# A change to a kernel

A Trainium2 kernel in raw Bass. Each change is traced through the code before it is run; then its result is given, and at the end why.

## The inputs

From the reference program:

~~~python
kernel_name = 'mk_adaln_d1_jaxref_r4_50fd78'
~~~

The reference program's inputs, by name, type and shape:

~~~text
L0_attn_x: float32 [8, 1024, 256]
L0_attn_W_q: float32 [256, 256]
L0_attn_W_k: float32 [256, 256]
L0_attn_W_v: float32 [256, 256]
L0_attn_W_o: float32 [256, 256]
L0_attn_W_down_kv: float32 [256, 64]
L0_attn_W_up_k: float32 [64, 256]
L0_attn_W_up_v: float32 [64, 256]
L0_ffn_w_gate: float32 [704, 256]
L0_ffn_w_up: float32 [704, 256]
L0_ffn_w_down: float32 [256, 704]
L0_c: float32 [8, 256]
L0_wmod: float32 [256, 1536]
~~~

## The kernel

This version passes the check below. Parts that the changes do not touch are left out, as marked.

~~~python
from contextlib import ExitStack
import concourse.bass as bass
from concourse import mybir
F32 = mybir.dt.float32
BF16 = mybir.dt.bfloat16
U32 = mybir.dt.uint32
ALU = mybir.AluOpType
ACT = mybir.ActivationFunctionType
AX = mybir.AxisListType
P = 128
B, S, D = 8, 1024, 256
H, HD, DL = 16, 16, 64
FF = 704
FP4_BLOCK = 16
EPS = 1e-5
DC = D // P
TILES = S // P
HALF = 512
UH = 4
UNITS = H // UH
TERMS = 6
KROWS = TERMS * HD
# ... lines 23 to 25 left out
VW = 32
ROWS = KROWS + 3
# ... lines 28 to 31 left out
GU = 2 * FF
GC = GU // P
def held(eng, value):
    return value if isinstance(value, int) else eng.compute_val(value)
def setup_stage(nc, ctx, t, keep):
    st = ctx.enter_context(ExitStack())
    def sb(name, shape, dt):
        return st.enter_context(nc.sbuf_tensor(name, shape, dt))
    def sem(name):
        return st.enter_context(nc.semaphore(name))
# ... lines 42 to 111 left out
def project_stage(nc, ctx, t, keep):
    st = ctx.enter_context(ExitStack())
    TH = HALF // P
    BLOCKS = 8
    RING = 8
    def sb(name, shape, dt):
        return st.enter_context(nc.sbuf_tensor(name, shape, dt))
    def sem(name):
        return st.enter_context(nc.semaphore(name))
# ... lines 121 to 133 left out
    v_out = [sb(f"v_out{i}", [P, TH, H, VW], F32) for i in range(2)]
    xt_ps = st.enter_context(nc.psum_tensor("xt_ps", [P, DC, HALF], F32))
    q_ps = st.enter_context(nc.psum_tensor("q_ps", [P, DC, HALF], F32))
    lat_ps = st.enter_context(nc.psum_tensor("lat_ps", [P, HALF], F32))
    v_ps = st.enter_context(nc.psum_tensor("v_ps", [P, HALF], F32))
    k_ps = st.enter_context(nc.psum_tensor("k_ps", [P, DC, HALF], F32))
    rows_loaded, v_preset, toeplitz_loaded = sem("rows_loaded"), sem("v_preset"), sem("toeplitz_loaded")
# ... lines 141 to 156 left out
    def _(sp):
# ... lines 158 to 176 left out
        def steps(b):
            for hf in range(2):
                if later(b, hf, 2):
                    load_x(*later(b, hf, 2))
# ... lines 181 to 187 stand in the diff
        sp.dma_start(keep["toeplitz"][:], t["toeplitz"]).then_inc(toeplitz_loaded, 16)
        load_stack(sp, t, keep["first_low"][0], Q_TERMS, 0, 0, Q_LOW, keep["first_low_loaded"])
        load_stack(sp, t, keep["first_low"][1], K_TERMS, 0, 0, K_LOW, keep["first_low_loaded"])
# ... lines 191 to 197 left out
    def _(dve):
# ... lines 199 to 202 left out
        def statistics(b, hf):
# ... lines 204 to 207 left out
            count = held(dve, TH * (h + 1))
# ... lines 209 to 214 left out
        def normalise(b, hf):
            h = 2 * b + hf
            dve.wait_ge(rstd_ready, h + 1)
            for i in range(TH):
                op = nc.vector.tensor_scalar(xhat[hf][:, i, :], x_in[hf][:, i, :], mean_var[:, i, 0:1],
                                             rstd[:, i:i + 1], ALU.subtract, ALU.mult)
                op.then_inc(xhat_ready, 1)
            dve.wait_ge(xhat_ready, TH * (h + 1))
            dve.sem_inc(x_free, 1)
# ... lines 224 to 246 left out
        def steps(b):
            for hf in range(2):
                if later(b, hf, 1):
                    normalise(*later(b, hf, 1))
                splits(b, hf)
# ... lines 252 to 269 stand in the diff
        def low_parts(b, hf):
            for n in range(BLOCKS):
# ... lines 272 to 274 left out
                nc.gpsimd.tensor_tensor(parts[:, n % RING, 2, :], rest[:, n % RING, :], parts[:, n % RING, 1, :],
                                        ALU.subtract).then_inc(low_ready, 1)
                if n == BLOCKS // 2 - 1 and later(b, hf, 2):
# ... lines 278 to 284 stand in the diff
        low_parts(B - 1, 1)
    @block.tensor
    def _(pe):
        def turn(b, hf):
# ... lines 289 to 310 left out
        def project_kv(b, hf):
# ... lines 312 to 317 left out
            for i in range(TH):
                at = (v_ps, lat_ps)[i // 2][:, i % 2 * D:(i % 2 + 1) * D]
# ... lines 320 to 322 left out
        def steps(b):
            for hf in range(2):
                project_q(b, hf)
                latent(b, hf)
                if later(b, hf, 1):
# ... lines 328 to 334 stand in the diff
    def _(act):
        for i in range(RING):
            act.sem_inc(parts_free[i], 16)
# ... lines 338 to 344 stand in the diff
            count = held(act, h + 1)
# ... lines 346 to 352 stand in the diff
                                     scale=keep["mod_cols"][:, bass.ds(n_mod + at, 1)]).then_inc(h_ready, 1)
        def copy_latent(b, hf):
            h = 2 * b + hf
            act.wait_ge(lat_ready, h + 1)
            nc.scalar.activation(lat_t[hf][:], lat_ps[0:DL, :], ACT.Copy).then_inc(lat_copied, 1)
# ... lines 358 to 372 left out
        def middle(b, hf, n):
            act.wait_ge(rest_ready, BLOCKS * (2 * b + hf) + n + 1)
            nc.scalar.activation(parts[:, n % RING, 1, :], rest[:, n % RING, :], ACT.Copy).then_inc(middle_ready, 1)
        def steps(b):
            for hf in range(2):
                for n in range(BLOCKS + 1):
# ... lines 379 to 385 left out
                        modulate(*later(b, hf, 1))
# ... lines 387 to 393 stand in the diff
def load_stack(sp, t, dst, terms, b, u, version, loaded):
    for n, part in enumerate(terms):
        sp.dma_start(dst[n * HD:(n + 1) * HD],
                     t["splits"][b, version, part, u * UH * HD:(u + 1) * UH * HD, :].rearrange(
                         "(h d) s -> d h s", d=HD)).then_inc(loaded, 16)
def attend_stage(nc, ctx, t, w):
    st = ctx.enter_context(ExitStack())
    STEPS = 16
    MAX_TILES = UH * TILES
    PER_STEP = MAX_TILES // STEPS
    AHEAD = MAX_TILES // 2
    DIAG = 4
# ... lines 406 to 460 stand in the diff
            eng.wait_ge(done, per_unit * unit + i - 1)
    def is_diagonal(g):
        return g % TILES // DIAG == g // TILES
    def diagonals_before(unit, g):
# ... lines 465 to 470 stand in the diff
            return None
        first = (g * PER_STEP + AHEAD) % MAX_TILES
# ... lines 473 to 535 stand in the diff
        full = FF // P
        for dst, src in ((w["wdn"][:], t["w_down"].rearrange("(k p) n -> p k n", p=P)),
                         (w["wgu"][:, 0:full, :], t["w_gate"][0:full * P, :].rearrange("(k p) n -> p k n", p=P)),
                         (w["wgu"][0:LAST_I, full, :], t["w_gate"][full * P:FF, :]),
                         (w["wgu"][LAST_I:P, full, :], t["w_up"][0:P - LAST_I, :]),
                         (w["wgu"][:, full + 1:GC, :], t["w_up"][P - LAST_I:FF, :].rearrange("(k p) n -> p k n", p=P))):
# ... lines 542 to 591 stand in the diff
        def max_tile(b, u, i, half):
# ... lines 593 to 598 left out
            mm = pe.matmul(max_ps[:, i % 2, half * HALF:(half + 1) * HALF], low[0][u][0:KROWS, h, qb * P:(qb + 1) * P],
                           low[1][u][0:KROWS, h, half * HALF:(half + 1) * HALF], start=True, stop=True)
            if half == 1:
# ... lines 602 to 611 stand in the diff
            if g == 0 and h == 0:
                pe.wait_ge(up_loaded[u % 2], 16 * 2 * TERMS * (2 * b + u // 2 + 1))
                pe.wait_ge(max_rows_loaded, 16 * 6 * (unit + 1))
            q0, q1 = hf * HALF, (hf + 1) * HALF
            turn = max(q0, min(kb * P, q1))
            ks = slice(kb * P, (kb + 1) * P)
            bank_was_free(pe, exp_done, unit, SCORE_TILES, i)
            if turn > q0:
# ... lines 620 to 655 stand in the diff
            unit = UNITS * b + u
            for g in range(STEPS):
                ahead = tiles_of(b, u, g, last)
                for h, halves in enumerate(((0,), (1, 2), (3,), ())):
                    scores(b, u, g, h)
# ... lines 661 to 668 stand in the diff
                    turn_maxima(unit + 1)
        def max_tiles(u, n):
            for i in range(n):
# ... lines 672 to 684 stand in the diff
            unit_steps(B - 1, u, False, u == UNITS - 1)
        for g in range(STEPS - LAG, STEPS):
            values(B - 1, UNITS - 1, g)
# ... lines 688 to 723 stand in the diff
        nc.vector.tensor_copy(ident_bf[:], w["ident"][:]).then_inc(ident_ready, 1)
        dve.wait_ge(const_loaded, 16)
        def maxima(b, u, i):
            at = S - P - i % TILES * P
            count = held(dve, MAX_TILES * (UNITS * b + u) + i + 1)
            dve.wait_ge(const_loaded, 16)
            dve.wait_ge(max_scores_ready, count)
            nc.vector.tensor_tensor_reduce(unread[:, i % 2, :], max_ps[:, i % 2, :], toeplitz[:, at:at + S],
                                           1.0, -3.0e38, ALU.mult, ALU.max,
                                           row_max[:, u % 2, i:i + 1]).then_inc(maxima_done, 1)
        def split_maxima(b, u, part):
            unit, whole = UNITS * b + u, row_max[:, u % 2]
            if part == 0:
                dve.wait_ge(maxima_done, MAX_TILES * (unit + 1))
                nc.vector.tensor_copy(max_parts[:, 0, :], whole).then_inc(max_parts_ready, 1)
            elif part == 1:
                dve.wait_ge(max_parts_ready, 3 * unit + 1)
                nc.vector.tensor_tensor(max_rest[:], whole, max_parts[:, 0, :],
                                        ALU.subtract).then_inc(max_rest_ready, 1)
                nc.vector.tensor_tensor(max_parts[:, 1, :], whole, max_parts[:, 0, :],
                                        ALU.subtract).then_inc(max_parts_ready, 1)
            else:
                dve.wait_ge(max_rest_ready, unit + 1)
                dve.wait_ge(max_parts_ready, 3 * unit + 2)
                nc.vector.tensor_tensor(max_parts[:, 2, :], max_rest[:], max_parts[:, 1, :],
                                        ALU.subtract).then_inc(max_parts_ready, 1)
# ... lines 750 to 771 stand in the diff
        FREE_STEPS = STEPS + STEPS // 2
        def round_weights(step):
            pieces = len(weights) * QUANT_STEPS
# ... lines 775 to 780 stand in the diff
                              weight_scale).then_inc(weight_step, 1)
        def unit_steps(b, u, last):
            unit = UNITS * b + u
            following = (b, u + 1) if u < UNITS - 1 else (b + 1, 0)
            for g in range(STEPS):
                ahead = tiles_of(b, u, g, last)
                for i in range(PER_STEP):
                    if ahead:
                        maxima(ahead[0], ahead[1], ahead[2] + i)
                    if not last and (g, i) in SPLIT_AT:
# ... lines 791 to 802 stand in the diff
            maxima(0, 0, i)
# ... lines 804 to 806 left out
        for i in range(AHEAD):
# ... lines 808 to 819 stand in the diff
def quantise_step(nc, step, x, buf, scale_part, last_steps_on="vector"):
# ... lines 821 to 827 stand in the diff
        return nc.vector.tensor_reduce(amax, in_blocks(x), AX.X, ALU.max, apply_absolute_value=True)
    if step == 1:
        return nc.vector.tensor_scalar(scale, amax, 1.0 / 6.0, 1e-12, ALU.mult, ALU.max)
# ... lines 831 to 842 left out
    engine = nc.gpsimd if last_steps_on == "gpsimd" else nc.vector
# ... lines 844 to 848 left out
    def sb(name, shape, dt):
        return st.enter_context(nc.sbuf_tensor(name, shape, dt))
    def sem(name):
        return st.enter_context(nc.semaphore(name))
# ... lines 853 to 875 left out
        nc.gpsimd.tensor_copy(select[:], w["ident"][0:B, 0:B].unsqueeze(2).broadcast_to([B, B, P])
                              ).then_inc(select_ready, 1)
# ... lines 878 to 960 left out
def feed_stage(nc, ctx, t, w):
# ... lines 962 to 972 left out
    def sb(name, shape, dt):
        return st.enter_context(nc.sbuf_tensor(name, shape, dt))
    def sem(name):
        return st.enter_context(nc.semaphore(name))
# ... lines 977 to 987 left out
    h2 = [sb(f"h2_{i}", [P, D], F32) for i in range(4)]
# ... lines 989 to 997 stand in the diff
    turn_ps = st.enter_context(nc.psum_tensor("fturn_ps", [P, HALF], F32))
# ... lines 999 to 1016 left out
# ... lines 1017 to 1026 stand in the diff
            iteration(B, i)
    @block.sync
    def _(sp):
        def load(b, i):
# ... lines 1031 to 1035 left out
                "(k h) d s -> (h d) k s", k=DC)).then_inc(tile_loaded[i % 4], 16)
# ... lines 1037 to 1043 stand in the diff
    def _(pe):
# ... lines 1045 to 1085 left out
        def iteration(b, i):
# ... lines 1087 to 1092 left out
            if tile_at(b, i, TURN_HIDDEN):
# ... lines 1094 to 1100 stand in the diff
            act.sem_inc(y_free[i], 16)
        def copy_turned(b, i):
            act.wait_ge(h2_turned, TILES * b + i + 1)
            nc.scalar.activation(turned[i % 2][:].rearrange("p k n -> p (k n)"), turn_ps[:, 0:DC * P],
                                 ACT.Copy).then_inc(turned_copied, 1)
# ... lines 1106 to 1121 left out
        def iteration(b, i):
# ... lines 1123 to 1126 left out
            if tile_at(b, i, GATE_UP):
# ... lines 1128 to 1134 stand in the diff
    def _(pool):
        nc.gpsimd.memset(minus_half[:], -0.5).then_inc(preset, 1)
        pool.wait_ge(preset, 1)
        def inverse_std(b, i):
            pool.wait_ge(var_ready, TILES * b + i + 1)
            nc.gpsimd.tensor_tensor(rstd[:], var_eps[:], minus_half[:], ALU.pow).then_inc(rstd_ready, 1)
        def modulate(b, i):
            n = TILES * b + i
            count, turned_count = held(pool, n + 1), held(pool, n - 3)
# ... lines 1144 to 1155 left out
        def hidden_product(b, i):
            n = TILES * b + i
            pool.wait_ge(hid_step, HID_STEPS * (n + 1))
            quantise_step(nc, 8, hid[i % 2][:], hid_buf[i % 2], hid_scale[i % 2], "gpsimd").then_inc(hid_rounded, 1)
            pool.wait_ge(hid_rounded, n + 1)
            quantise_step(nc, 9, hid[i % 2][:], hid_buf[i % 2], hid_scale[i % 2], "gpsimd").then_inc(hid_done, 1)
        def iteration(b, i):
# ... lines 1163 to 1166 left out
            if tile_at(b, i, ROUND_INPUT):
# ... lines 1168 to 1174 stand in the diff
        def residual(b, i):
            n = TILES * b + i
            dve.wait_ge(projected, n + 1)
            nc.vector.tensor_tensor(x1[i][:], out_ps[:, 0:D], res_in[i % 4][:], ALU.add).then_inc(x1_ready, 1)
        def statistics(b, i, step):
# ... lines 1180 to 1183 left out
            elif step == 1:
                count = held(dve, 2 * n + 1)
# ... lines 1186 to 1191 left out
        def normalise(b, i):
            n = TILES * b + i
            dve.wait_ge(rstd_ready, n + 1)
            dve.wait_ge(scaled_ready, n)
            nc.vector.tensor_scalar(normed[:], x1[i][:], mean_var[:, 0:1], rstd[:], ALU.subtract,
                                    ALU.mult).then_inc(normed_ready, 1)
# ... lines 1198 to 1224 left out
        def iteration(b, i):
# ... lines 1226 to 1229 left out
            for step in range(H2_STEPS):
# ... lines 1231 to 1234 left out
                if tile_at(b, i, NORM):
                    if step == 0:
                        residual(*tile_at(b, i, NORM))
                    elif step <= 3:
# ... lines 1239 to 1257 stand in the diff
        w = {"ident": sb(ctx, "ident_sb", [P, P]), "silu_c": sb(ctx, "silu_c", [P, DC, B]),
# ... lines 1259 to 1265 stand in the diff
                keep = dict(w)
# ... lines 1267 to 1284 left out
def constants():
    import numpy as np
    decay = float(np.float32(0.01))
# ... lines 1288 to 1302 stand in the diff
    import concourse.bacc as _bacc
# ... lines 1304 to 1315 left out
~~~

## The check

Each version is built for the chip and then run in the instruction-level simulator with its race detector on. The run must end, and the outputs must be finite and agree with the reference within bounds. A version can fail by a data race, a semaphore race, a deadlock, NaN or inf, wrong values, a read of memory that it has not written, or a refusal by the build. The simulator fills memory that was never written with NaN and refuses most reads of bytes that still belong to an earlier tile. The race detector takes semaphore waits and drains, with what follows from them, as order. Queue order serves between TensorE's matmuls and transposes, except in the row-tile case below; on another engine it does not order a compute instruction's write after an earlier compute instruction's read, whatever the distance. It also counts as data races, when nothing orders them, two engines on one PSUM bank and 32-partition quadrant, reads included; two matmuls from different row tiles of one tiling mode into one bank and quadrant; and two Pool instructions in which different Q7 cores both read or both write the same 16 partitions, the cores being counted from each operand's start partition. A wait on an engine's compute instruction covers its earlier compute instructions. Most reads of SBUF or PSUM bytes last written under another tensor's name are refused, padding included.

## Change 1, to the kernel above

~~~diff
--- before.py
+++ after.py
@@ -181,7 +181,7 @@
                 store(b, hf)
         load_x(0, 0)
         load_x(0, 1)
-        with sp.Fori(0, B - 1) as b:
+        for b in range(0, B - 1):
             steps(b)
         for i in range(RING):
             sp.wait_ge(parts_free[i], 16 * (1 + BLOCKS // RING * 2))
@@ -252,18 +252,15 @@
         statistics(0, 0)
         normalise(0, 0)
         statistics(0, 1)
-        with dve.Fori(0, B - 1) as b:
+        for b in range(0, B - 1):
             steps(b)
         steps(B - 1)
     @block.gpsimd
     def _(pool):
         nc.gpsimd.memset(minus_half[:], -0.5).then_inc(v_preset, 1)
         for i in range(2):
-            nc.gpsimd.memset(v_out[i][:], 0.0).then_inc(v_preset, 1)
+            nc.gpsimd.memset(v_out[i][:], 1.0).then_inc(v_preset, 1)
         pool.wait_ge(v_preset, 3)
-        for i in range(2):
-            nc.gpsimd.memset(v_out[i][:, :, :, HD:HD + 1], 1.0).then_inc(v_preset, 1)
-        pool.wait_ge(v_preset, 5)
         def inverse_std(h):
             pool.wait_ge(var_ready, h + 1)
             nc.gpsimd.tensor_tensor(rstd[:], var_eps[:], minus_half[:], ALU.pow).then_inc(rstd_ready, 1)
@@ -278,7 +275,7 @@
                     inverse_std(2 * b + hf + 2)
         inverse_std(0)
         inverse_std(1)
-        with pool.Fori(0, B - 1) as b:
+        for b in range(0, B - 1):
             low_parts(b, 0)
             low_parts(b, 1)
         low_parts(B - 1, 0)
@@ -328,7 +325,7 @@
                     turn(*later(b, hf, 1))
                 project_kv(b, hf)
         turn(0, 0)
-        with pe.Fori(0, B - 1) as b:
+        for b in range(0, B - 1):
             steps(b)
         steps(B - 1)
     @block.scalar
@@ -338,7 +335,7 @@
         for i in range(2):
             act.sem_inc(v_free[i], 16 * UNITS)
         act.sem_inc(lat_free, 1)
-        act.wait_ge(v_preset, 5)
+        act.wait_ge(v_preset, 3)
         n_mod = DC * B
         def modulate(b, hf):
             h = 2 * b + hf
@@ -346,7 +343,7 @@
             for k in range(DC):
                 at = held(act, k * B + b)
                 if k == 0:
-                    act.wait_ge(v_preset, 5)
+                    act.wait_ge(v_preset, 3)
                     act.wait_ge(xt_ready, count)
                 nc.scalar.activation(h_t[hf][:, k, :], xt_ps[:, k, :], ACT.Identity,
                                      bias=keep["mod_cols"][:, bass.ds(at, 1)],
@@ -387,7 +384,7 @@
                     if n == 4:
                         copy_v(b, hf)
         modulate(0, 0)
-        with act.Fori(0, B - 1) as b:
+        for b in range(0, B - 1):
             steps(b)
         steps(B - 1)
     st.close()
@@ -406,55 +403,57 @@
     SCORE_TILES = STEPS * UH
     LAG = 2
     PROBS = 4
-    UP_EXP = 1
-    OUT_STORES = UH
+    DIAG_EXP = 1
+    OUTS = 4
     def sb(name, shape, dt):
         return st.enter_context(nc.sbuf_tensor(name, shape, dt))
     def sem(name):
         return st.enter_context(nc.semaphore(name))
-    low = [[first] + [sb(f"{n}_low{i}", [ROWS, UH, S], BF16) for i in range(1, UNITS)]
+    low = [[first[0:ROWS]] + [sb(f"{n}_low{i}", [ROWS, UH, S], BF16) for i in range(1, UNITS)]
            for n, first in zip("qk", w["first_low"])]
     up = [[sb(f"{n}_up{i}", [ROWS, UH, S], BF16) for i in range(2)] for n in "qk"]
-    v = [sb(f"v{i}", [P, TILES, UH, VW], F32) for i in range(UNITS)]
+    v = [sb(f"v{i}", [P, TILES, UH, VW], F32) for i in range(2)]
     probs = sb("probs", [P, PROBS, UH, HALF], F32)
-    up_probs = sb("up_probs", [P, 2, UH, P], F32)
+    diag = sb("diag", [P, 2, UH, P], F32)
+    shift = sb("shift", [P, 2, UH, HALF], F32)
     toeplitz = w["toeplitz"]
-    unserved = sb("unserved", [P, P], BF16)
-    up_limit = sb("up_limit", [P, P], F32)
+    diag_decay = sb("diag_decay", [P, P], F32)
     unread = sb("unread", [P, 2, S], BF16)
     row_max = sb("row_max", [P, 2, UH * TILES], F32)
     max_rest = sb("max_rest", [P, UH * TILES], F32)
     max_parts = sb("max_parts", [P, 3, UH * TILES], BF16)
     max_turned = sb("max_turned", [3 * UH * TILES, P], BF16)
+    max_whole = sb("max_whole", [UH * TILES, P], F32)
     ident_bf = sb("ident_bf", [P, P], BF16)
-    out_t = sb("out_t", [P, 2, HALF], F32)
-    sums = sb("sums", [P, 2, UH * HALF // P], F32)
-    inverse = sb("inverse", [P, 2, UH * HALF // P], F32)
-    inverse_rows = sb("inverse_rows", [P, 2, HALF], F32)
-    weight_buf = sb("weight_buf", [P, 2, GU], F32)
-    weight_scale = sb("weight_scale", [P, 4, GU // FP4_BLOCK], F32)
+    out_t = sb("out_t", [P, OUTS, HALF], F32)
+    inverse = sb("inverse_rows", [P, 2, HALF], F32)
+    minus_one = sb("minus_one", [P, 1], F32)
+    weight_buf = [first[:].rearrange("p h s -> p (h s)").bitcast(F32) for first in w["first_low"]]
+    weight_scale = weight_buf[0][:, GU:GU + 4 * (GU // FP4_BLOCK)].rearrange("p (a n) -> p a n", a=4)
     max_ps = st.enter_context(nc.psum_tensor("max_ps", [P, 2, S], F32))
     score_ps = st.enter_context(nc.psum_tensor("score_ps", [P, 2, HALF], F32))
     side_ps = st.enter_context(nc.psum_tensor("side_ps", [P, UH, P], F32))
     pv_ps = st.enter_context(nc.psum_tensor("pv_ps", [P, HALF], F32))
     turned_max = side_ps[0:3 * UH * TILES, 0, 0:P // 2].bitcast(BF16)
-    unserved_loaded, weights_loaded, weight_step = sem("unserved_loaded"), sem("weights_loaded"), sem("weight_step")
+    turned_whole = side_ps[0:UH * TILES, 1, :]
+    weights_loaded, weight_step = sem("weights_loaded"), sem("weight_step")
     wmod_loaded = sem("wmod_loaded")
+    max_stored, shift_loaded = sem("max_stored"), [sem(f"shift_loaded{i}") for i in range(2)]
     const_loaded, minus_ones_set, ident_ready = sem("const_loaded"), sem("minus_ones_set"), sem("ident_ready")
     low_loaded = [w["first_low_loaded"]] + [sem(f"low_loaded{i}") for i in range(1, UNITS)]
     up_loaded = [sem(f"up_loaded{i}") for i in range(2)]
-    v_loaded = [sem(f"v_loaded{i}") for i in range(UNITS)]
+    v_loaded = [sem(f"v_loaded{i}") for i in range(2)]
     max_rows_loaded = sem("max_rows_loaded")
     max_scores_ready, max_parts_ready, max_rest_ready = (
         sem("max_scores_ready"), sem("max_parts_ready"), sem("max_rest_ready"))
     max_turn_ready, max_turn_copied = sem("max_turn_ready"), sem("max_turn_copied")
-    scores_ready, diag_added, pv_done = sem("scores_ready"), sem("diag_added"), sem("pv_done")
-    out_copied, sums_stored, sums_loaded, inverted = (
-        sem("out_copied"), sem("sums_stored"), sem("sums_loaded"), sem("inverted"))
-    inverse_stored, inverse_loaded, out_normal = sem("inverse_stored"), sem("inverse_loaded"), sem("out_normal")
-    out_stored = [sem(f"out_stored{i}") for i in range(2)]
+    scores_ready, pv_done = sem("scores_ready"), sem("pv_done")
+    diag_ready, diag_copied, diag_decayed, diag_shifted, diag_exp_done = (
+        sem("diag_ready"), sem("diag_copied"), sem("diag_decayed"), sem("diag_shifted"), sem("diag_exp_done"))
+    out_copied, inverted, out_normal = sem("out_copied"), sem("inverted"), sem("out_normal")
+    sums_moved = [sem(f"sums_moved{i}") for i in range(2)]
+    out_stored = [sem(f"out_stored{i}") for i in range(OUTS)]
     maxima_done, exp_done = sem("maxima_done"), sem("exp_done")
-    up_ready, up_limited, up_exp_done = sem("up_ready"), sem("up_limited"), sem("up_exp_done")
     block = st.enter_context(nc.Block())
     def bank_was_free(eng, done, unit, per_unit, i):
         if not (isinstance(unit, int) and per_unit * unit + i < 2):
@@ -465,6 +464,8 @@
         return 2 * DIAG * unit + sum(is_diagonal(j) for j in range(g))
     def steps_back(b, u, g, n):
         return (b, u, g - n) if g >= n else (b if u > 0 else b - 1, (u - 1) % UNITS, g - n + STEPS)
+    def steps_on(b, u, g):
+        return (b, u, g + 1) if g < STEPS - 1 else (b if u < UNITS - 1 else b + 1, (u + 1) % UNITS, 0)
     def tiles_of(b, u, g, last):
         later = 1 if g < STEPS // 2 else 2
         if last and later == 1 or isinstance(b, int) and UNITS * b + u + later >= UNITS * B:
@@ -473,63 +474,74 @@
         return (b, u + later, first) if u + later < UNITS else (b + 1, (u + later) % UNITS, first)
     @block.sync
     def _(sp):
-        sp.dma_start(up_limit[:], t["up_limit"]).then_inc(const_loaded, 16)
+        sp.dma_start(diag_decay[:], t["diag_decay"]).then_inc(const_loaded, 16)
         def load_low(b, u):
             load_stack(sp, t, low[0][u], Q_TERMS, b, u, Q_LOW, low_loaded[u])
             load_stack(sp, t, low[1][u], K_TERMS, b, u, K_LOW, low_loaded[u])
         def load_up(b, u):
             load_stack(sp, t, up[0][u % 2], Q_TERMS, b, u, Q_UP, up_loaded[u % 2])
             load_stack(sp, t, up[1][u % 2], K_TERMS, b, u, K_UP, up_loaded[u % 2])
-            sp.dma_start(v[u][:].rearrange("p k h c -> p k (h c)"), t["v"][b, u]).then_inc(v_loaded[u], 16)
+        def load_v(b, u):
+            sp.dma_start(v[u % 2][:].rearrange("p k h c -> p k (h c)"), t["v"][b, u]).then_inc(v_loaded[u % 2], 16)
         def load_max_rows(unit, u):
-            sp.wait_ge(max_turn_copied, unit + 1)
+            sp.wait_ge(max_turn_copied, 2 * (unit + 1))
             n = UH * TILES
             for q in (low[0][u], up[0][u % 2]):
                 for i in range(3):
                     sp.dma_start(q[KROWS + i:KROWS + i + 1].rearrange("o h (c q) -> o (h c) q", q=P),
                                  max_turned[i * n:(i + 1) * n, :]).then_inc(max_rows_loaded, 16)
-        def turn_sums(b, u, hf):
+            if unit > 0:
+                sp.wait_ge(shift_loaded[1], 16 * unit)
+            sp.dma_start(t["max_whole"], max_whole[:]).then_inc(max_stored, 16)
+        def load_shift(unit, hf):
+            sp.wait_ge(max_stored, 16 * (unit + 1))
+            if unit > 0:
+                sp.wait_ge(diag_shifted, 2 * DIAG * (unit - 1) + DIAG * (hf + 1))
+            sp.dma_start(shift[:, hf], t["max_whole"].rearrange("(h c) q -> h (c q)", c=TILES)[
+                :, hf * HALF:(hf + 1) * HALF].unsqueeze(0).broadcast_to([P, UH, HALF])).then_inc(shift_loaded[hf], 16)
+        def move_sums(unit, hf):
+            n = 2 * unit + hf
+            sp.wait_ge(out_copied, n + 1)
+            if unit > 0:
+                sp.wait_ge(out_normal, n - 1)
+            for h in range(UH):
+                sp.dma_start(inverse[h * VW:h * VW + HD, hf, :],
+                             out_t[h * VW + HD:(h + 1) * VW, n % OUTS, :]).then_inc(sums_moved[hf], 16)
+        def store_out(b, u, hf):
             n = 2 * (UNITS * b + u) + hf
-            sp.wait_ge(out_copied, n + 1)
-            sp.dma_start(t["sums"][hf], out_t[HD:P:VW, hf, :]).then_inc(sums_stored, 16)
-            sp.wait_ge(sums_stored, 16 * (n + 1))
-            sp.dma_start(sums[:, hf, :], t["sums"][hf].rearrange("h (a c) -> (h a) c", a=P // UH)
-                         ).then_inc(sums_loaded, 16)
-        def spread_inverse(b, u, hf):
-            n = 2 * (UNITS * b + u) + hf
-            sp.wait_ge(inverted, n + 1)
-            sp.dma_start(t["inverse"][hf].rearrange("h (a c) -> (h a) c", a=P // UH), inverse[:, hf, :]
-                         ).then_inc(inverse_stored, 16)
-            sp.wait_ge(inverse_stored, 16 * (n + 1))
-            sp.dma_start(inverse_rows[:, hf, :], t["inverse"][hf].unsqueeze(1).broadcast_to(
-                [UH, VW, HALF])).then_inc(inverse_loaded, 16)
-        def store_out(b, u, hf):
-            sp.wait_ge(out_normal, 2 * (UNITS * b + u) + hf + 1)
+            sp.wait_ge(out_normal, n + 1)
             for h in range(UH):
                 sp.dma_start(t["attn_t"][b, u * UH + h, :, hf * HALF:(hf + 1) * HALF],
-                             out_t[h * VW:h * VW + HD, hf, :]).then_inc(out_stored[hf], 16)
+                             out_t[h * VW:h * VW + HD, n % OUTS, :]).then_inc(out_stored[n % OUTS], 16)
         def step(b, u, last):
             unit = UNITS * b + u
-            if not (isinstance(unit, int) and unit == 0):
+            before = (b if u > 0 else b - 1, (u - 1) % UNITS)
+            if unit > 0:
                 sp.wait_ge(exp_done, SCORE_TILES * unit)
+                sp.wait_ge(diag_copied, 2 * DIAG * unit)
             if not (last and u >= UNITS - 2):
                 load_low(b if u < 2 else b + 1, (u + 2) % UNITS)
             if not (last and u == UNITS - 1):
                 load_up(b if u < UNITS - 1 else b + 1, (u + 1) % UNITS)
-            if not (isinstance(unit, int) and unit == 0):
-                before = (b if u > 0 else b - 1, (u - 1) % UNITS)
+            if unit > 0:
+                load_shift(unit, 1)
+                sp.wait_ge(pv_done, STEPS * unit)
+            if not (last and u == UNITS - 1):
+                load_v(b if u < UNITS - 1 else b + 1, (u + 1) % UNITS)
+            if unit > 0:
+                move_sums(unit - 1, 1)
                 store_out(*before, 0)
-                turn_sums(*before, 1)
-                spread_inverse(*before, 1)
                 store_out(*before, 1)
-            turn_sums(b, u, 0)
+            move_sums(unit, 0)
             if not (last and u == UNITS - 1):
                 load_max_rows(unit + 1, (u + 1) % UNITS)
-            spread_inverse(b, u, 0)
+                load_shift(unit + 1, 0)
         load_up(0, 0)
+        load_v(0, 0)
         load_low(0, 1)
-        sp.dma_start(unserved[:], t["unserved"].bitcast(BF16)).then_inc(unserved_loaded, 16)
         load_max_rows(0, 0)
+        load_shift(0, 0)
+        load_shift(0, 1)
         for at, source in enumerate((2, 5, 3, 4)):
             sp.dma_start(w["wmod_hi"][:, :, at, :], t["wmod"][:, source * D:(source + 1) * D].rearrange(
                 "(k p) n -> p k n", p=P)).then_inc(wmod_loaded, 16)
@@ -542,50 +554,67 @@
             sp.dma_start(dst, src).then_inc(weights_loaded, 16)
         for u in range(UNITS):
             step(0, u, False)
-        with sp.Fori(1, B - 1) as b:
+        for b in range(1, B - 1):
             for u in range(UNITS):
                 step(b, u, False)
         for u in range(UNITS):
             step(B - 1, u, True)
+        move_sums(UNITS * B - 1, 1)
         store_out(B - 1, UNITS - 1, 0)
-        turn_sums(B - 1, UNITS - 1, 1)
-        spread_inverse(B - 1, UNITS - 1, 1)
         store_out(B - 1, UNITS - 1, 1)
-        for i in range(2):
-            sp.wait_ge(out_stored[i], 16 * OUT_STORES * UNITS * B)
+        for i in range(OUTS):
+            sp.wait_ge(out_stored[i], 16 * UH * 2 * UNITS * B // OUTS)
     @block.gpsimd
     def _(pool):
         for i in range(UNITS):
             nc.gpsimd.memset(low[1][i][KROWS:KROWS + 3], -1.0).then_inc(minus_ones_set, 1)
         for i in range(2):
             nc.gpsimd.memset(up[1][i][KROWS:KROWS + 3], -1.0).then_inc(minus_ones_set, 1)
-        def add_diagonal(b, u, g):
-            unit, at = UNITS * b + u, g % DIAG * P
-            count = held(pool, diagonals_before(unit, g + 1))
-            pool.wait_ge(minus_ones_set, UNITS + 2)
-            pool.wait_ge(up_exp_done, count)
-            nc.gpsimd.tensor_tensor(probs[:, g % PROBS, :, at:at + P], probs[:, g % PROBS, :, at:at + P],
-                                    up_probs[:, g % 2], ALU.add).then_inc(diag_added, 1)
-        def normalise(b, u, hf):
-            count = held(pool, 16 * (2 * (UNITS * b + u) + hf + 1))
-            pool.wait_ge(minus_ones_set, UNITS + 2)
-            pool.wait_ge(inverse_loaded, count)
-            nc.gpsimd.tensor_tensor(out_t[:, hf, :], out_t[:, hf, :], inverse_rows[:, hf, :],
+        pool.wait_ge(minus_ones_set, UNITS + 2)
+        nc.gpsimd.memset(minus_one[:], -1.0).then_inc(minus_ones_set, 1)
+        nc.gpsimd.memset(inverse[:], 1.0).then_inc(minus_ones_set, 1)
+        pool.wait_ge(const_loaded, 16)
+        pool.wait_ge(minus_ones_set, UNITS + 4)
+        def decay_diagonal(unit, g):
+            n = diagonals_before(unit, g)
+            pool.wait_ge(diag_copied, n + 1)
+            if unit > 0 and g == TILES + DIAG:
+                pool.wait_ge(out_normal, 2 * unit)
+            if n > 0:
+                pool.wait_ge(diag_shifted, n)
+            nc.gpsimd.tensor_tensor(diag[:, g % 2], diag[:, g % 2], diag_decay[:].unsqueeze(1).broadcast_to([P, UH, P]),
+                                    ALU.mult).then_inc(diag_decayed, 1)
+        def shift_diagonal(unit, g):
+            n, hf, at = diagonals_before(unit, g), g // TILES, g % DIAG * P
+            pool.wait_ge(diag_decayed, n + 1)
+            pool.wait_ge(shift_loaded[hf], 16 * (unit + 1))
+            nc.gpsimd.tensor_tensor(diag[:, g % 2], diag[:, g % 2], shift[:, hf, :, at:at + P],
+                                    ALU.subtract).then_inc(diag_shifted, 1)
+        def normalise(unit, hf):
+            n = 2 * unit + hf
+            pool.wait_ge(diag_shifted, min(2 * DIAG * (unit + 1) + DIAG, 2 * DIAG * UNITS * B))
+            if n > 0:
+                pool.wait_ge(out_normal, n)
+            pool.wait_ge(sums_moved[hf], 16 * UH * (unit + 1))
+            nc.gpsimd.tensor_tensor(inverse[:, hf, :], inverse[:, hf, :], minus_one[:].broadcast_to([P, HALF]),
+                                    ALU.pow).then_inc(inverted, 1)
+            pool.wait_ge(inverted, n + 1)
+            nc.gpsimd.tensor_tensor(out_t[:, n % OUTS, :], out_t[:, n % OUTS, :], inverse[:, hf, :],
                                     ALU.mult).then_inc(out_normal, 1)
-        def unit_steps(b, u):
+        def unit_steps(unit):
             for g in range(DIAG):
-                add_diagonal(b, u, g)
-            if not (isinstance(b, int) and b == 0 and u == 0):
-                normalise(b if u > 0 else b - 1, (u - 1) % UNITS, 1)
+                decay_diagonal(unit, g)
+                shift_diagonal(unit, g)
+            if unit > 0:
+                normalise(unit - 1, 0)
+                normalise(unit - 1, 1)
             for g in range(TILES + DIAG, STEPS):
-                add_diagonal(b, u, g)
-            normalise(b, u, 0)
-        for u in range(UNITS):
-            unit_steps(0, u)
-        with pool.Fori(1, B) as b:
-            for u in range(UNITS):
-                unit_steps(b, u)
-        normalise(B - 1, UNITS - 1, 1)
+                decay_diagonal(unit, g)
+                shift_diagonal(unit, g)
+        for unit in range(UNITS * B):
+            unit_steps(unit)
+        normalise(UNITS * B - 1, 0)
+        normalise(UNITS * B - 1, 1)
     @block.tensor
     def _(pe):
         pe.wait_ge(ident_ready, 1)
@@ -602,10 +631,10 @@
                 mm.then_inc(max_scores_ready, 1)
         def turn_maxima(unit):
             pe.wait_ge(max_parts_ready, 3 * (unit + 1))
-            if not (isinstance(unit, int) and unit == 0):
-                pe.wait_ge(up_limited, 2 * DIAG * unit - DIAG)
-            pe.transpose(turned_max,
-                         max_parts[:].rearrange("p t n -> p (t n)"), ident_bf[:]).then_inc(max_turn_ready, 1)
+            if unit > 0:
+                pe.wait_ge(diag_copied, 2 * DIAG * unit - DIAG)
+            pe.transpose(turned_max, max_parts[:].rearrange("p t n -> p (t n)"), ident_bf[:])
+            pe.transpose(turned_whole, row_max[:, unit % 2], w["ident"][:]).then_inc(max_turn_ready, 1)
         def scores(b, u, g, h):
             hf, kb = g // TILES, g % TILES
             unit, i = UNITS * b + u, UH * g + h
@@ -620,36 +649,33 @@
                 mm = pe.matmul(score_ps[:, i % 2, 0:turn - q0], up[1][u % 2][:, h, ks],
                                up[0][u % 2][:, h, q0:turn], start=True, stop=True)
             if is_diagonal(g):
-                at = score_ps[:, i % 2, turn - q0:turn - q0 + P]
-                pe.matmul(at, low[1][u][:, h, ks], low[0][u][:, h, ks], start=True, stop=False)
-                mm = pe.matmul(at, ident_bf[:], unserved[:], start=False, stop=True)
                 turn += P
             if q1 > turn:
                 mm = pe.matmul(score_ps[:, i % 2, turn - q0:HALF], low[1][u][:, h, ks],
                                low[0][u][:, h, turn:q1], start=True, stop=True)
             mm.then_inc(scores_ready, 1)
-        def up_diagonals(b, u, g, last):
+        def diagonals(b, u, g):
             unit, kb = UNITS * b + u, g % TILES
             ks = slice(kb * P, (kb + 1) * P)
-            if g == TILES + DIAG and not last:
-                pe.wait_ge(max_turn_copied, unit + 2)
-            pe.wait_ge(up_limited, diagonals_before(unit, g))
+            if g == 0 and unit == 0 or g == TILES + DIAG and unit < UNITS * B - 1:
+                pe.wait_ge(max_turn_copied, 2 * (unit + 1 + (g > 0)))
+            pe.wait_ge(diag_copied, diagonals_before(unit, g))
             for h in range(UH):
-                mm = pe.matmul(side_ps[:, h, :], up[1][u % 2][:, h, ks], up[0][u % 2][:, h, ks],
+                mm = pe.matmul(side_ps[:, h, :], low[1][u][0:KROWS, h, ks], low[0][u][0:KROWS, h, ks],
                                start=True, stop=True)
-            mm.then_inc(up_ready, 1)
+            mm.then_inc(diag_ready, 1)
         def values(b, u, g):
             hf, kb = g // TILES, g % TILES
             unit = UNITS * b + u
             if g == 0:
-                pe.wait_ge(v_loaded[u], 16 * (b + 1))
+                pe.wait_ge(v_loaded[u % 2], 16 * (unit // 2 + 1))
             if kb == 0:
                 pe.wait_ge(out_copied, 2 * unit + hf)
             if is_diagonal(g):
-                pe.wait_ge(diag_added, diagonals_before(unit, g + 1))
+                pe.wait_ge(diag_exp_done, diagonals_before(unit, g + 1))
             pe.wait_ge(exp_done, SCORE_TILES * unit + UH * (g + 1))
             for h in range(UH):
-                mm = pe.matmul(pv_ps[h * VW:(h + 1) * VW, :], v[u][:, kb, h, :], probs[:, g % PROBS, h, :],
+                mm = pe.matmul(pv_ps[h * VW:(h + 1) * VW, :], v[u % 2][:, kb, h, :], probs[:, g % PROBS, h, :],
                                start=(kb == 0), stop=(kb == TILES - 1))
             mm.then_inc(pv_done, 1)
         def unit_steps(b, u, first, last):
@@ -661,8 +687,8 @@
                     if ahead:
                         for j in halves:
                             max_tile(ahead[0], ahead[1], ahead[2] + j // 2, j % 2)
-                    if h == 1 and is_diagonal(g):
-                        up_diagonals(b, u, g, last)
+                    if h == 1 and is_diagonal((g + 1) % STEPS) and not (last and g == STEPS - 1):
+                        diagonals(*steps_on(b, u, g))
                 if not (first and g < LAG):
                     values(*steps_back(b, u, g, LAG))
                 if g == 9 and not last:
@@ -672,13 +698,13 @@
                 for half in range(2):
                     max_tile(0, u, i, half)
         max_tiles(0, MAX_TILES)
-        pe.wait_ge(unserved_loaded, 16)
-        pe.wait_ge(minus_ones_set, UNITS + 2)
+        pe.wait_ge(minus_ones_set, UNITS + 4)
         turn_maxima(0)
         max_tiles(1, AHEAD)
+        diagonals(0, 0, 0)
         for u in range(UNITS):
             unit_steps(0, u, u == 0, False)
-        with pe.Fori(1, B - 1) as b:
+        for b in range(1, B - 1):
             for u in range(UNITS):
                 unit_steps(b, u, False, False)
         for u in range(UNITS):
@@ -688,36 +714,52 @@
     @block.scalar
     def _(act):
         def copy_out(unit, hf):
-            act.wait_ge(pv_done, TILES * (2 * unit + hf + 1))
-            if not (isinstance(unit, int) and unit == 0):
-                act.wait_ge(out_stored[hf], 16 * OUT_STORES * unit)
-            nc.scalar.activation(out_t[:, hf, :], pv_ps[:], ACT.Copy).then_inc(out_copied, 1)
+            n = 2 * unit + hf
+            act.wait_ge(pv_done, TILES * (n + 1))
+            if n >= OUTS:
+                act.wait_ge(out_stored[n % OUTS], 16 * UH * (n // OUTS))
+            nc.scalar.activation(out_t[:, n % OUTS, :], pv_ps[:], ACT.Copy).then_inc(out_copied, 1)
         def exp(unit, g, h):
             i = UH * g + h
+            first = P if is_diagonal(g) and g % DIAG == 0 else 0
+            end = HALF - P if is_diagonal(g) and g % DIAG == DIAG - 1 else HALF
             act.wait_ge(scores_ready, SCORE_TILES * unit + i + 1)
-            nc.scalar.activation(probs[:, g % PROBS, h, :], score_ps[:, i % 2, :], ACT.Exp).then_inc(exp_done, 1)
-        def up_exps(b, u, g):
-            act.wait_ge(up_limited, diagonals_before(UNITS * b + u, g + 1))
-            nc.scalar.activation(up_probs[:, g % 2], up_probs[:, g % 2], ACT.Exp).then_inc(up_exp_done, 1)
+            nc.scalar.activation(probs[:, g % PROBS, h, first:end], score_ps[:, i % 2, first:end],
+                                 ACT.Exp).then_inc(exp_done, 1)
+        def copy_diagonal(b, u, g):
+            n = diagonals_before(UNITS * b + u, g)
+            act.wait_ge(diag_ready, n + 1)
+            if n >= 2:
+                act.wait_ge(diag_exp_done, n - 1)
+            nc.scalar.activation(diag[:, g % 2], side_ps[:], ACT.Copy).then_inc(diag_copied, 1)
+        def diagonal_exp(b, u, g):
+            unit, at = UNITS * b + u, g % DIAG * P
+            act.wait_ge(exp_done, SCORE_TILES * unit + UH * (g + 1))
+            act.wait_ge(diag_shifted, diagonals_before(unit, g + 1))
+            nc.scalar.activation(probs[:, g % PROBS, :, at:at + P], diag[:, g % 2], ACT.Exp).then_inc(diag_exp_done, 1)
         def unit_steps(b, u, first):
             unit = UNITS * b + u
+            last = unit == UNITS * B - 1
             for g in range(STEPS):
                 if not (first and g < PROBS):
                     act.wait_ge(pv_done, STEPS * unit + g - PROBS + 1)
                 for h in range(UH):
                     exp(unit, g, h)
-                    if h == UP_EXP and not (first and g == 0) and is_diagonal((g - 1) % STEPS):
-                        up_exps(*steps_back(b, u, g, 1))
+                    if h == DIAG_EXP and not (first and g == 0) and is_diagonal((g - 1) % STEPS):
+                        diagonal_exp(*steps_back(b, u, g, 1))
+                if is_diagonal((g + 1) % STEPS) and not (last and g == STEPS - 1):
+                    copy_diagonal(*steps_on(b, u, g))
                 if g == 1 and not first:
                     copy_out(unit - 1, 1)
                 if g == TILES + 1:
                     copy_out(unit, 0)
+        copy_diagonal(0, 0, 0)
         for u in range(UNITS):
             unit_steps(0, u, u == 0)
-        with act.Fori(1, B) as b:
+        for b in range(1, B):
             for u in range(UNITS):
                 unit_steps(b, u, False)
-        up_exps(B - 1, UNITS - 1, STEPS - 1)
+        diagonal_exp(B - 1, UNITS - 1, STEPS - 1)
         copy_out(UNITS * B - 1, 1)
     @block.vector
     def _(dve):
@@ -750,22 +792,10 @@
         def copy_turned(unit):
             dve.wait_ge(max_turn_ready, unit + 1)
             dve.wait_ge(max_rows_loaded, 16 * 6 * unit)
+            if unit > 0:
+                dve.wait_ge(max_stored, 16 * unit)
             nc.vector.tensor_copy(max_turned[:], turned_max).then_inc(max_turn_copied, 1)
-        def limit_up(b, u, g):
-            n = diagonals_before(UNITS * b + u, g)
-            count, added = held(dve, n + 1), held(dve, n - 1)
-            dve.wait_ge(const_loaded, 16)
-            if not (isinstance(n, int) and n < 2):
-                dve.wait_ge(diag_added, added)
-            dve.wait_ge(up_ready, count)
-            nc.vector.tensor_tensor(up_probs[:, g % 2], side_ps[:], up_limit[:].unsqueeze(1).broadcast_to([P, UH, P]),
-                                    ALU.min).then_inc(up_limited, 1)
-        def invert(b, u, hf):
-            n = 2 * (UNITS * b + u) + hf
-            count = held(dve, 16 * (n + 1))
-            dve.wait_ge(const_loaded, 16)
-            dve.wait_ge(sums_loaded, count)
-            nc.vector.reciprocal(inverse[:, hf, :], sums[:, hf, :]).then_inc(inverted, 1)
+            nc.vector.tensor_copy(max_whole[:], turned_whole).then_inc(max_turn_copied, 1)
         gu = w["wgu"][:].rearrange("p k n -> p (k n)")
         weights = (w["wdn"][:].rearrange("p k n -> p (k n)"), gu[:, 0:GU], gu[:, GU:2 * GU])
         SPLIT_AT = ((7, 1), (8, 0), (8, 1))
@@ -775,6 +805,8 @@
             for n in range(pieces * step // FREE_STEPS, pieces * (step + 1) // FREE_STEPS):
                 if n == 0:
                     dve.wait_ge(weights_loaded, 16 * 5)
+                    dve.wait_ge(exp_done, SCORE_TILES * (UNITS * (B - 1) + 1))
+                    dve.wait_ge(diag_copied, 2 * DIAG * (UNITS * (B - 1) + 1))
                 else:
                     dve.wait_ge(weight_step, n)
                 quantise_step(nc, n % QUANT_STEPS, weights[n // QUANT_STEPS], weight_buf,
@@ -791,12 +823,6 @@
                         split_maxima(*following, SPLIT_AT.index((g, i)))
                     if not last and (g, i) == (10, 0):
                         copy_turned(unit + 1)
-                    if i == PER_STEP - 1 and is_diagonal(g):
-                        limit_up(b, u, g)
-                if g == 6 and not (isinstance(unit, int) and unit == 0):
-                    invert(b if u > 0 else b - 1, (u - 1) % UNITS, 1)
-                if g == 14:
-                    invert(b, u, 0)
                 if not ahead:
                     round_weights(STEPS * (u - UNITS) + g + FREE_STEPS)
         for i in range(MAX_TILES):
@@ -808,12 +834,11 @@
             maxima(0, 1, i)
         for u in range(UNITS):
             unit_steps(0, u, False)
-        with dve.Fori(1, B - 1) as b:
+        for b in range(1, B - 1):
             for u in range(UNITS):
                 unit_steps(b, u, False)
         for u in range(UNITS):
             unit_steps(B - 1, u, u == UNITS - 1)
-        invert(B - 1, UNITS - 1, 1)
         dve.wait_ge(weight_step, QUANT_STEPS * len(weights))
         dve.wait_ge(wmod_loaded, 16 * 4)
     st.close()
@@ -821,7 +846,7 @@
     width = x.shape[-1]
     n = width // FP4_BLOCK
     amax, scale, inverse, lowered = (scale_part[:, i, 0:n] for i in range(4))
-    unit_x, magic = buf[:, 0, 0:width], buf[:, 1, 0:width]
+    unit_x, magic = buf[0][:, 0:width], buf[1][:, 0:width]
     by_block = lambda v: v.unsqueeze(2).broadcast_to([P, n, FP4_BLOCK])
     in_blocks = lambda v: v.rearrange("p (n c) -> p n c", c=FP4_BLOCK)
     if step == 0:
@@ -989,9 +1014,9 @@
     silu = sb("silu", [P, FF], F32)
     hid = [sb(f"hid{i}", [P, FF], F32) for i in range(2)]
     hid_t = [sb(f"hid_t{i}", [P, IC, P], F32) for i in range(2)]
-    hid_buf = [sb(f"hid_buf{i}", [P, 2, FF], F32) for i in range(2)]
+    hid_buf = [[sb(f"hid_buf{i}{n}", [P, FF], F32) for n in "um"] for i in range(2)]
     hid_scale = [sb(f"hid_scale{i}", [P, 4, FF // FP4_BLOCK], F32) for i in range(2)]
-    h2_buf = [sb(f"h2_buf{i}", [P, 2, D], F32) for i in range(2)]
+    h2_buf = [[sb(f"h2_buf{i}{n}", [P, D], F32) for n in "um"] for i in range(2)]
     h2_scale = [sb(f"h2_scale{i}", [P, 4, D // FP4_BLOCK], F32) for i in range(2)]
     y_out = [sb(f"y_out{i}", [P, D], F32) for i in range(2)]
     gu_ps = st.enter_context(nc.psum_tensor("gu_ps", [P, 3 * HALF], F32))
@@ -1017,10 +1042,10 @@
     def tile_at(b, i, lag):
         b, i = b + (i - lag) // TILES, (i - lag) % TILES
         return None if isinstance(b, int) and not 0 <= b < B else (b, i)
-    def run(loop, iteration):
+    def run(iteration):
         for i in range(TILES):
             iteration(0, i)
-        with loop(1, B) as b:
+        for b in range(1, B):
             for i in range(TILES):
                 iteration(b, i)
         for i in range(max(DOWN, STORE)):
@@ -1037,7 +1062,7 @@
             sp.dma_start(res_in[i % 4][:], t["x"][b, i * P:(i + 1) * P, :]).then_inc(tile_loaded[i % 4], 16)
         for i in range(TILES):
             load(0, i)
-        with sp.Fori(1, B) as b:
+        for b in range(1, B):
             for i in range(TILES):
                 load(b, i)
     @block.tensor
@@ -1094,7 +1119,7 @@
                 turn_hidden(*tile_at(b, i, TURN_HIDDEN))
             if tile_at(b, i, GATE_UP):
                 gate_up(*tile_at(b, i, GATE_UP))
-        run(pe.Fori, iteration)
+        run(iteration)
     @block.scalar
     def _(act):
         for i in range(2):
@@ -1128,7 +1153,7 @@
                 silu_gate(*tile_at(b, i, GATE_UP))
             if tile_at(b, i, STORE):
                 store(*tile_at(b, i, STORE))
-        run(act.Fori, iteration)
+        run(iteration)
         for i in range(2):
             act.wait_ge(y_free[i], 16 * (1 + N // 2))
     @block.gpsimd
@@ -1168,7 +1193,7 @@
                 input_product(*tile_at(b, i, ROUND_INPUT))
             if tile_at(b, i, HIDDEN):
                 hidden_product(*tile_at(b, i, HIDDEN))
-        run(pool.Fori, iteration)
+        run(iteration)
     @block.vector
     def _(dve):
         dve.sem_inc(down_free, 1)
@@ -1239,19 +1264,18 @@
                         statistics(*tile_at(b, i, NORM), step - 1)
             if tile_at(b, i, DOWN):
                 residual_out(*tile_at(b, i, DOWN))
-        run(dve.Fori, iteration)
+        run(iteration)
     st.close()
 def block_kernel(nc, x, wq, wk, wv, wo, w_down_kv, w_up_k, w_up_v, w_gate, w_up, w_down, c, wmod,
-                 ident, decay_rows, toeplitz, unserved, up_limit, out, stages="spaf"):
+                 ident, decay_rows, toeplitz, diag_decay, out, stages="spaf"):
     t = {"x": x, "wq": wq, "wk": wk, "wv": wv, "wo": wo, "w_down_kv": w_down_kv, "w_up_k": w_up_k,
          "w_up_v": w_up_v, "w_gate": w_gate, "w_up": w_up, "w_down": w_down, "c": c, "wmod": wmod,
-         "ident": ident, "decay_rows": decay_rows, "toeplitz": toeplitz, "unserved": unserved,
-         "up_limit": up_limit, "out": out}
+         "ident": ident, "decay_rows": decay_rows, "toeplitz": toeplitz,
+         "diag_decay": diag_decay, "out": out}
     t["splits"] = nc.dram_tensor("splits", (B, 4, 3, D, S), BF16, kind="Internal").ap()
     t["v"] = nc.dram_tensor("v_padded", (B, UNITS, P, TILES, UH * VW), F32, kind="Internal").ap()
     t["attn_t"] = nc.dram_tensor("attn_t", (B, H, HD, S), F32, kind="Internal").ap()
-    t["sums"] = nc.dram_tensor("sums_dram", (2, UH, HALF), F32, kind="Internal").ap()
-    t["inverse"] = nc.dram_tensor("inverse_dram", (2, UH, HALF), F32, kind="Internal").ap()
+    t["max_whole"] = nc.dram_tensor("max_whole_dram", (UH * TILES, P), F32, kind="Internal").ap()
     with ExitStack() as ctx:
         def sb(stack, name, shape, dt=F32):
             return stack.enter_context(nc.sbuf_tensor(name, shape, dt))
@@ -1259,7 +1283,7 @@
              "wgu": sb(ctx, "wgu", [P, GC, D]), "wdn": sb(ctx, "wdn", [P, DC, FF]),
              "wmod_hi": sb(ctx, "wmod_hi", [P, DC, 4, D])}
         with ExitStack() as middle:
-            w["first_low"] = [sb(middle, n + "_low0", [ROWS, UH, S], BF16) for n in "qk"]
+            w["first_low"] = [sb(middle, n + "_low0", [P, UH, S], BF16) for n in "qk"]
             w["first_low_loaded"] = middle.enter_context(nc.semaphore("low_loaded0"))
             w["toeplitz"] = sb(middle, "toeplitz_sb", [P, TOEPLITZ])
             with ExitStack() as front:
@@ -1288,15 +1312,12 @@
     centred = np.arange(S) - S / 2.0
     rows = np.exp(decay * np.stack([-centred, centred]))
     ahead = np.arange(TOEPLITZ)[None, :] - (S - P) - np.arange(P)[:, None]
-    before = np.arange(P)[None, :] < np.arange(P)[:, None]
-    large = np.float32(-2.0 ** 100)
-    unserved = np.where(before, large, np.float32(0))
+    behind = np.arange(P)[:, None] - np.arange(P)[None, :]
     return {
         "ident": np.eye(P, dtype=np.float32),
         "decay_rows": np.ascontiguousarray(np.broadcast_to(rows.astype(np.float32), (P, 2, S))),
         "toeplitz": np.exp(-2.0 * decay * np.maximum(ahead, 0)).astype(np.float32),
-        "unserved": (unserved.view(np.uint32) >> 16).astype(np.uint16),
-        "up_limit": np.where(before, np.float32(3.0e38), large),
+        "diag_decay": np.exp(-2.0 * decay * np.maximum(behind, 0)).astype(np.float32),
     }
 def kernel(**inputs):
     import numpy as _np
~~~

### Trace

1. Hunks in order.
- Project stage: `Fori` becomes Python loops. `v_out` is preset to 1.0 whole, so `v_preset` ends at 3.
- Attend stage allocation: `low[..][0]` becomes `first[0:ROWS]`; `v` shrinks to 2 slots and `out_t` grows to 4; new `diag`, `shift`, `diag_decay`, `max_whole`, `minus_one`; `weight_buf` and `weight_scale` alias `first_low`; `turned_whole` joins `side_ps`; semaphores are replaced.
- SP: `load_v`, `load_shift`, `move_sums`, reordered `step`.
- Pool: decay, shift, and normalise by `pow`.
- PE: second transpose, diagonals into `side_ps`, no diagonal in `score_ps`.
- ACT: trimmed `exp`, `copy_diagonal`, `diagonal_exp`, 4-slot `copy_out`.
- DVE: second copy in `copy_turned`, extra waits in `round_weights`, `limit_up` and `invert` gone.
- Quantise buffers become lists; feed loops unroll; in the arguments and constants `diag_decay` takes the place of `unserved` and `up_limit`.

2. Does the preset still add up? One memset plus two gives 3; Pool and both printed ACT waits ask 3. Columns 16..31 of `v` are now all one, so rows h*32+16..31 of `pv_ps` each hold the sum. `move_sums` copies exactly those 16 partitions onto `inverse[h*VW:h*VW+HD]`. The other inverse rows keep 1.0 from the memset, and 1 to the power -1 stays 1. `copy_v` is left out.

3. Space and aliasing. Added: shift 16384, `max_whole` 512, `out_t` 4096, `minus_one` up to 32, total 21024 bytes. Removed: `v` 8192, `weight_buf` 11264, `weight_scale` 1408, `unserved` 256, sums and old inverse 256, total 21376. The total falls. Each `first_low` is 4*1024 bf16 = 2048 F32; 1408 + 352 = 1760 fits. Partitions 99..127 are written by `quantise_step` before being read, under the same tensor's name.

4. Can the alias be written while unit 28 still reads `low[..][0]`? `tiles_of` first returns None at unit 30, g = 8, giving step -32+8+24 = 0. At n = 0 DVE waits `exp_done` 64*29 and `diag_copied` 8*29. These cover unit 28's scores and diagonals, and its maxima matmuls precede them on PE. The last `load_low` of slot 0 is in b = 6, u = 2; with `last`, `load_low` fills only slots 2 and 3. Ordered.

5. Stale scores: for g = 1, columns 128:256 of `score_ps` are not written, yet `exp` reads 0:512. Were they ever written? g = 0 writes 128:512 in both banks, and its own exp skips 0:128. g = 2 reads 256:384, last written by g = 1. g = 3 stops at 384. For g = 12..15 the pattern repeats after full writes at g = 4..11. The stale values were already exponentiated, so they are finite, and `diagonal_exp` overwrites that block after `act.wait_ge(exp_done, ...)`. `values` waits `diag_exp_done`.

6. Arithmetic of the diagonal: for k > q the low form carries exp(decay*(k-q)) where the inverse is wanted; `diag_decay` supplies exp(-2*decay*(k-q)), with partition k and column q, and 1 elsewhere. Then `shift` subtracts the row maximum. `row_max` index is h*8+c by the rearrangement in `load_max_rows`; `"(h c) q -> h (c q)"` agrees.

7. `side_ps`, one bank, is it shared without conflict? `turn_maxima(unit+1)` at g = 9 waits `diag_copied` 8*(unit+1)-4, the four early diagonals. `diagonals` for g = 12, issued at g = 11, waits `max_turn_copied` 2*(unit+2); for unit 0, g = 0, it waits 2. Every other diagonal waits for all earlier copies. So PE, ACT and DVE never overlap there. The Trainium skill's PSUM page says a first matmul clears bits, not data, so the second transpose leaves the first result; F32 input, identity and output match. `row_max` is overwritten only after `copy_turned` waited on `max_turn_ready`: unit u+3 overwrites parity u+1 from step g = 8 of unit u+1. The unit 0 call of `copy_turned` lies in left-out lines.

8. DRAM `max_whole`. Rewriting for unit+1 waits only `shift_loaded[1]`; is the hf 0 reader ordered? `move_sums(unit, 0)` comes first and waits `out_copied` 2*unit+1. That follows `pv_done`, `diag_exp_done`, `diag_shifted`, and Pool's wait on `shift_loaded[0]` 16*(unit+1). The chain closes it. Loading waits `max_stored` 16*(unit+1), and the SBUF `max_whole` overwrite waits `max_stored` 16*unit. `shift` reuse waits `diag_shifted` 8*(unit-1)+4*(hf+1).

9. `diag` slots: g and the running count n share parity (g = 12 is n = 4). ACT copying n waits `diag_exp_done` n-1, which covers element n-2. That exp runs in the same or an earlier ACT step, before the copy. Pool decay waits `diag_copied` n+1, shift waits `diag_decayed` n+1, exp waits `diag_shifted` n+1. In-place order holds.

10. `out_t` and `inverse`: n = 4 waits `out_stored[0]` 64; each use adds four DMAs of 16. The final wait is 16*4*64/4 = 1024, matching 16 uses per slot. `move_sums` waits `out_normal` n-1, covering the reader of n-2. Normalise waits `sums_moved[hf]` 64*(unit+1) before changing `out_t`, so the DMA read is ordered; the store waits `out_normal` n+1.

11. Pool cores: the 3-row memsets start at partition 96, so core 0 does them, while `minus_one` and `inverse` use core 6 there. `pool.wait_ge(minus_ones_set, UNITS + 2)` stands between. The total is 8, which both Pool and PE wait for; later operands all start at partition 0. Pool operands are all SBUF. ACT does the PSUM copy, as required since the skill's PSUM page bars GpSimd.

12. Deadlock, middle unit u. SP step: `exp_done` 64u, `load_shift(u,1)`, `pv_done` 16u (PE at g = 1), `move_sums(u-1,1)` on `out_copied` 2u (ACT after g = 1). Then Pool normalises, having needed only g = 0..3 shifts, and SP stores. `move_sums(u,0)` waits for ACT at g = 9; `load_max_rows(u+1)` for DVE at g = 10. ACT at g = 13 needs Pool's g = 12 shift, which follows those normalisations and `shift_loaded[1]`, already issued. No cycle. Unit 0 has both shifts and v preloaded. At the end normalise waits min(260, 256), and SP's last `move_sums` wants `out_normal` 62, given in unit 31.

13. Reloads: `v[(u+1)%2]` waits `pv_done` 16u; PE waits 16*(unit//2+1). `low` and `up` wait `exp_done` 64u and `diag_copied` 8u. `tile_at`, `tiles_of` and `bank_was_free` already take integers, so the unrolling only substitutes values.

14. Weighing: no printed line fails. The riskiest access is DVE writing `weight_buf` over `first_low`, closed by `dve.wait_ge(diag_copied, 2 * DIAG * (UNITS * (B - 1) + 1))` with its `exp_done` partner. What remains is in left-out lines, so a pass is forecast.

Verdict before the run: it passes the check (chance of passing: 83 in 100).

### Result

The version passed the check. It also gave the right result on a Trainium2 chip.

## Why change 1 passed

A near version failed with a data race:

~~~text
RaceCondition: Serialization hazard (Pool instruction with Q7 core 0 writing SBUF partitions 96-111 then Pool instruction with Q7 core 6 writing SBUF partitions 96-111): the earlier instruction is Pool instruction #158 and engine Pool is only synchronized with Pool instructions through #152 when the current instruction issues; two Q7 cores both reading, or both writing, the same 16 SBUF partitions at the same time can corrupt data and hang the Pool engine (seen on trn2 hardware). Make the Pool engine wait for the earlier instruction's completion before it issues the current one.
Earlier instruction:
[cut]
~~~

From that version to this one (the hunks that bear on the fault; 5 others are left out):

~~~diff
--- before.py
+++ after.py
@@ -571,4 +571,5 @@
         for i in range(2):
             nc.gpsimd.memset(up[1][i][KROWS:KROWS + 3], -1.0).then_inc(minus_ones_set, 1)
+        pool.wait_ge(minus_ones_set, UNITS + 2)
         nc.gpsimd.memset(minus_one[:], -1.0).then_inc(minus_ones_set, 1)
         nc.gpsimd.memset(inverse[:], 1.0).then_inc(minus_ones_set, 1)
~~~

The easiest place to break is Pool's start in the attend stage. The six memsets `low[1][i][KROWS:KROWS + 3]` and `up[1][i][KROWS:KROWS + 3]` start at partition 96, so Q7 core 0 writes 96 to 98. `minus_one[:]` and `inverse[:]` cover 128 partitions from 0, so core 6 writes 96 to 111. The deciding rule is the message's: two Q7 cores writing the same 16 partitions need the earlier instruction's completion before the later issues. The GPSIMD page supports it: consecutive Pool instructions are no barrier between cores.

`pool.wait_ge(minus_ones_set, UNITS + 2)` sits between the groups, and 4 + 2 = 6 is exactly the number of partition-96 memsets. The near version lacked only that line there. Its message shows core 0 then core 6 writing 96-111, with Pool synchronized only through #152 when #158 was the earlier instruction. The pair is likely the last `up` memset and `minus_one`, since the buffers are not named.

Before change 1 the same six memsets stood, and each Pool instruction after them was preceded by `pool.wait_ge(minus_ones_set, UNITS + 2)` in `add_diagonal` and `normalise`. The change deleted `add_diagonal`, rewrote `normalise` without that wait and added full-height memsets, so the wait had to move. The later `UNITS + 4` wait covers both new memsets before `tensor_tensor` work.

The trace in hindsight. The forecast was right. Step 11 decided it: it set core 0 against core 6 on the partitions from 96 and closed the pair with the `UNITS + 2` wait. Step 14 ranked the `weight_buf` alias as riskiest, while the near run broke at the memsets of step 11.

Step 7 left unit 0's `copy_turned` call to left-out lines, and step 2 left `copy_v` out. Step 6 inferred the exponent sign of the low form, since the lines that build it are not printed. The pass and the correct chip result settle these three doubts for this version.

To carry over. When a change adds full-height Pool writes after Pool writes that start at a higher partition, count Q7 cores from each operand's start and check that a Pool wait covers every earlier one, especially where the functions that held that wait were removed or rewritten.
